# A change to a kernel

A Trainium2 kernel in Tile for eight cores. Each change is traced through the code before it is run; then its result is given, and at the end why.

## The inputs

From the reference program:

~~~python
kernel_name = 'mk_vit_tower_cls_d1_tok_img512_r4_693f46'
~~~

The reference program's inputs, by name, type and shape, before any split over the cores:

~~~text
x: bfloat16 [128, 64, 64, 128]
cls_tok: bfloat16 [1, 1, 128]
L0_tok_conv_w: bfloat16 [3, 3, 1, 128]
L0_tok_conv_b: bfloat16 [128]
L0_attn_W_proj: bfloat16 [128, 128, 4]
L0_attn_W_filt: bfloat16 [128, 128, 3]
L0_ffn_Wg: bfloat16 [128, 8]
L0_ffn_W1: bfloat16 [8, 128, 512]
L0_ffn_b1: bfloat16 [8, 512]
L0_ffn_W2: bfloat16 [8, 512, 128]
L0_ffn_b2: bfloat16 [8, 128]
L0_ffn_ln_g: bfloat16 [128]
L0_ffn_ln_b: bfloat16 [128]
L0_ffn_out_g: bfloat16 [128]
L0_ffn_out_b: bfloat16 [128]
~~~

## The kernel

This version passes the check below.

~~~python
import numpy as np
import concourse.bass as bass
import concourse.tile as tile
from concourse import mybir
from concourse.libnrt import PhysicalAddress, logical_to_physical_core_id, get_dma_mask_from_physical
BF = mybir.dt.bfloat16
F32 = mybir.dt.float32
U32 = mybir.dt.uint32
ALU = mybir.AluOpType
ACTF = mybir.ActivationFunctionType
NP_BF = mybir.dt.np(BF) if hasattr(mybir.dt, "np") else None
EPS = 1e-5
NPAIR = 8
BATCHES = [(0, 1), (2, 3), (4, 5), (6, 7)]
def input_shard_spec():
    return {"x": (("core_a", "core_b", "hbm"), None, None, None)}
def _bf16(a):
    import ml_dtypes
    return np.ascontiguousarray(np.asarray(a, np.float64).astype(np.float32).astype(ml_dtypes.bfloat16))
def _constants():
    R = np.zeros((2, 64, 3, 2, 8))
    for i in range(2):
        for dy in range(3):
            for oy in range(8):
                lo, hi = 8 * oy - 1 + dy, 8 * oy + 6 + dy
                R[i, max(lo, 0):min(hi, 63) + 1, dy, i, oy] = 1.0 / 64
    R = R.reshape(128, 48)
    t = np.arange(64)[:, None]
    w = np.pi * (2 * np.arange(64)[None, :] + 1) / 128
    C, S = np.cos(t * w), np.sin(t * w)
    def blk(m):
        z = np.zeros((128, 128))
        z[:64, :64] = m
        z[64:, 64:] = m
        return z
    fwd = np.stack([blk(C - S), blk(C), blk(-S)], 1)
    inv = np.stack([blk((C - S).T), blk(-S.T), blk(-C.T)], 1) / 64
    half = 64
    tt = np.arange(65)[:, None]
    fr = 10000.0 ** (-np.arange(half) / half)
    phi = tt * fr[None, :]
    pe = np.concatenate([np.sin(phi), np.cos(phi)], 1)
    Gr, Gi = C.T @ pe[:64], -S.T @ pe[:64]
    dup = lambda g: np.concatenate([g, g], 0).T
    G = np.stack([dup(Gr), dup(Gi - Gr), dup(Gr + Gi),
                  np.concatenate([pe[1:], pe[1:]], 0).T,
                  np.repeat(pe[:1], 128, 0).T], 1)
    ident = np.eye(128)[:, None, :]
    cb = np.concatenate([R.reshape(128, 1, 48).reshape(128, 48), ident.reshape(128, 128),
                         fwd.reshape(128, 384), inv.reshape(128, 384)], 1)
    return _bf16(cb), np.ascontiguousarray(G.reshape(128, 640).astype(np.float32))
def kernel(tc, ins, outs):
    nc = tc.nc
    out = outs[0]
    x = ins["x"]
    cb_np, G_np = _constants()
    cb_d = nc.inline_tensor(cb_np, name="const_bf")
    G_d = nc.inline_tensor(G_np, name="const_g")
    PE, ACT, DVE, POOL, SP = nc.tensor, nc.scalar, nc.vector, nc.gpsimd, nc.sync
    import contextlib
    with contextlib.ExitStack() as es:
        cpool = es.enter_context(tc.tile_pool(name="const", bufs=1))
        xpool = es.enter_context(tc.tile_pool(name="xin", bufs=8))
        wk = es.enter_context(tc.tile_pool(name="work", bufs=3))
        sm = es.enter_context(tc.tile_pool(name="small", bufs=4))
        hp = es.enter_context(tc.tile_pool(name="hT", bufs=3))
        ps_s = es.enter_context(tc.tile_pool(name="ps_s", bufs=2, space=bass.MemoryType.PSUM))
        ps_m = es.enter_context(tc.tile_pool(name="ps_m", bufs=3, space=bass.MemoryType.PSUM))
        ps_h = es.enter_context(tc.tile_pool(name="ps_h", bufs=2, space=bass.MemoryType.PSUM))
        ps_o = es.enter_context(tc.tile_pool(name="ps_o", bufs=1, space=bass.MemoryType.PSUM))
        cb = cpool.tile([128, 944], BF, name="cb")
        ACT.dma_start(out=cb[:], in_=cb_d[:, :])
        Rm = cb[:, 0:48]
        ident = cb[:, 48:176]
        fwd = [cb[:, 176 + 128 * k:176 + 128 * (k + 1)] for k in range(3)]
        inv = [cb[:, 560 + 128 * k:560 + 128 * (k + 1)] for k in range(3)]
        rows = cpool.tile([43, 128], BF, name="rows")
        ACT.dma_start(out=rows[0:9, :], in_=ins["L0_tok_conv_w"].rearrange("a b o c -> (a b o) c"))
        ACT.dma_start(out=rows[9:41, :], in_=ins["L0_ffn_b1"].rearrange("e (k c) -> (e k) c", c=128))
        ACT.dma_start(out=rows[41:42, :], in_=ins["L0_ffn_ln_g"].rearrange("(o c) -> o c", o=1))
        ACT.dma_start(out=rows[42:43, :], in_=ins["L0_ffn_ln_b"].rearrange("(o c) -> o c", o=1))
        convb = cpool.tile([1, 128], BF, name="convb")
        ACT.dma_start(out=convb[:], in_=ins["L0_tok_conv_b"].rearrange("(o c) -> o c", o=1))
        clsb = cpool.tile([128, 128], BF, name="clsb")
        ACT.dma_start(out=clsb[:], in_=ins["cls_tok"][0, 0, :].partition_broadcast(128))
        Wp = cpool.tile([128, 512], BF, name="Wp")
        ACT.dma_start(out=Wp[:], in_=ins["L0_attn_W_proj"].rearrange("w v s -> w (v s)"))
        Wf = cpool.tile([128, 384], BF, name="Wf")
        ACT.dma_start(out=Wf[:], in_=ins["L0_attn_W_filt"].rearrange("w v s -> w (v s)"))
        G = cpool.tile([128, 5, 128], F32, name="G")
        ACT.dma_start(out=G[:], in_=G_d[:, :].rearrange("p (f k) -> p f k", f=5))
        Wg = cpool.tile([128, 8], BF, name="Wg")
        ACT.dma_start(out=Wg[:], in_=ins["L0_ffn_Wg"][:, :])
        b2 = cpool.tile([8, 128], BF, name="b2")
        ACT.dma_start(out=b2[:], in_=ins["L0_ffn_b2"][:, :])
        og = cpool.tile([128, 128], BF, name="og")
        ACT.dma_start(out=og[:], in_=ins["L0_ffn_out_g"][:].partition_broadcast(128))
        ob = cpool.tile([128, 128], BF, name="ob")
        ACT.dma_start(out=ob[:], in_=ins["L0_ffn_out_b"][:].partition_broadcast(128))
        W1 = cpool.tile([128, 8, 512], BF, name="W1")
        W2 = cpool.tile([128, 8, 4, 128], BF, name="W2")
        for g in range(2):
            e0, e1 = 4 * g, 4 * g + 4
            ACT.dma_start(out=W1[:, e0:e1, :], in_=ins["L0_ffn_W1"][e0:e1].rearrange("e c h -> c e h"))
            ACT.dma_start(out=W2[:, e0:e1, :, :].rearrange("p e k d -> p (e k) d"),
                          in_=ins["L0_ffn_W2"][e0:e1].rearrange("e (k p) d -> p (e k) d", p=128))
        ones = cpool.tile([1, 128], BF, name="ones")
        DVE.memset(ones[:], 1.0)
        mhalf = cpool.tile([128, 2], F32, name="mhalf")
        DVE.memset(mhalf[:], -0.5)
        iota = cpool.tile([128, 8], F32, name="iota")
        for e in range(8):
            DVE.memset(iota[:, e:e + 1], float(e))
        tp = ps_m.tile([128, 512], F32, name="m")
        PE.matmul(tp[:, 0:43], lhsT=rows[:, :], rhs=ident[0:43, 0:43], start=True, stop=True)
        cols = cpool.tile([128, 43], F32, name="cols")
        DVE.tensor_copy(out=cols[:], in_=tp[:, 0:43])
        b1c = cols[:, 9:41]
        lng, lnb = cols[:, 41:42], cols[:, 42:43]
        cw = cols[:, 0:9].rearrange("p (a b) -> p a b", b=3)
        wk15 = cpool.tile([128, 5, 3], F32, name="wk15")
        DVE.tensor_tensor(out=wk15[:, 1, :], in0=cw[:, :, 0], in1=cw[:, :, 1], op=ALU.add)
        DVE.tensor_tensor(out=wk15[:, 2, :], in0=cw[:, :, 1], in1=cw[:, :, 2], op=ALU.add)
        DVE.tensor_tensor(out=wk15[:, 0, :], in0=wk15[:, 1, :], in1=cw[:, :, 2], op=ALU.add)
        DVE.tensor_copy(out=wk15[:, 3, :], in_=cw[:, :, 0])
        DVE.tensor_copy(out=wk15[:, 4, :], in_=cw[:, :, 2])
        diag = cpool.tile([128, 15, 128], BF, name="diag")
        for k in range(15):
            DVE.tensor_scalar(out=diag[:, k, :], in0=ident, scalar1=wk15[:, k // 3, k % 3:k % 3 + 1], scalar2=None, op0=ALU.mult)
        Wf32 = cpool.tile([128, 3, 128], F32, name="Wf32")
        DVE.tensor_copy(out=Wf32[:], in_=Wf[:].rearrange("w (v s) -> w s v", s=3))
        Ff = cpool.tile([128, 3, 3, 128], F32, name="Ff")
        Ft = cpool.tile([128, 2, 3, 128], F32, name="Ft")
        for f in range(5):
            fp = ps_m.tile([128, 512], F32, name="m")
            PE.matmul(fp[:, 0:384], lhsT=G[:, f, :], rhs=Wf32[:].rearrange("p s v -> p (s v)"), start=True, stop=True)
            src = fp[:, 0:384].rearrange("p (s v) -> p s v", s=3)
            if f < 3:
                DVE.tensor_copy(out=Ff[:, :, f, :], in_=src)
            else:
                DVE.tensor_copy(out=Ft[:, f - 3, :, :], in_=src)
        S_tiles = []
        for k in range(2):
            st = cpool.tile([128, 15, 16, 8], BF, name=f"S{k}")
            POOL.memset(st[:], 0.0)
            S_tiles.append(st)
        fin = cpool.tile([128, NPAIR, 128], BF, name="fin")
        recv = cpool.tile([128, 8, NPAIR, 128], BF, name="recv")
        Ccls = cpool.tile([128, 3, 128], BF, name="Ccls")
        def stats(src):
            st = sm.tile([128, 6], F32, name="st6")
            DVE.bn_stats(out=st[:], in_=src)
            mv = sm.tile([128, 2], F32, name="mv")
            DVE.bn_aggr(out=mv[:], in_=st[:])
            return mv
        def rsqrt(mv):
            v = sm.tile([128, 1], F32, name="ve")
            DVE.tensor_scalar(out=v[:], in0=mv[:, 1:2], scalar1=EPS, scalar2=None, op0=ALU.add)
            r = sm.tile([128, 1], F32, name="rstd")
            POOL.tensor_tensor(out=r[:], in0=v[:], in1=mhalf[:, 0:1], op=ALU.pow)
            return r
        def project(hsrc):
            mv = stats(hsrc)
            r = rsqrt(mv)
            x1 = wk.tile([128, 128], BF, name="x1")
            DVE.tensor_scalar(out=x1[:], in0=hsrc, scalar1=mv[:, 0:1], scalar2=r[:], op0=ALU.subtract, op1=ALU.mult)
            tps = ps_m.tile([128, 128], BF, name="m")
            PE.transpose(tps[:, 0:128], x1[:], ident)
            x1T = wk.tile([128, 128], BF, name="x1T")
            ACT.copy(out=x1T[:], in_=tps[:, 0:128])
            pp = ps_m.tile([128, 512], F32, name="m")
            PE.matmul(pp[:], lhsT=x1T[:], rhs=Wp[:], start=True, stop=True)
            xs = wk.tile([128, 4, 128], BF, name="xs")
            ACT.copy(out=xs[:], in_=pp[:].rearrange("p (v s) -> p s v", s=4))
            return xs
        def ffn_front(h2, nm):
            mv = stats(h2[:])
            v = sm.tile([128, 2], F32, name="ve2")
            DVE.tensor_scalar(out=v[:, 0:1], in0=mv[:, 1:2], scalar1=EPS, scalar2=None, op0=ALU.add)
            DVE.tensor_scalar(out=v[:, 1:2], in0=mv[:, 1:2], scalar1=1.0 + EPS, scalar2=EPS * EPS, op0=ALU.mult, op1=ALU.add)
            r = sm.tile([128, 2], F32, name="rstd2")
            POOL.tensor_tensor(out=r[:], in0=v[:], in1=mhalf[:], op=ALU.pow)
            xl = wk.tile([128, 128], F32, name="xl" + nm)
            DVE.tensor_scalar(out=xl[:], in0=h2[:], scalar1=mv[:, 0:1], scalar2=r[:, 0:1], op0=ALU.subtract, op1=ALU.mult)
            xh = wk.tile([128, 128], BF, name="xh")
            DVE.tensor_scalar(out=xh[:], in0=h2[:], scalar1=mv[:, 0:1], scalar2=r[:, 1:2], op0=ALU.subtract, op1=ALU.mult)
            tps = ps_m.tile([128, 128], BF, name="m")
            PE.transpose(tps[:, 0:128], xh[:], ident)
            return xl, tps
        def gates_of(xnT_cols):
            lp = ps_m.tile([128, 512], F32, name="m")
            PE.matmul(lp[:, 0:8], lhsT=xnT_cols, rhs=Wg[:], start=True, stop=True)
            lg = sm.tile([128, 8], F32, name="lg")
            DVE.tensor_copy(out=lg[:], in_=lp[:, 0:8])
            top = sm.tile([128, 8], F32, name="top")
            DVE.max(out=top[:], in_=lg[:])
            idx = sm.tile([128, 8], U32, name="idx")
            DVE.max_index(out=idx[:], in_max=top[:], in_values=lg[:])
            d = sm.tile([128, 1], F32, name="d")
            DVE.tensor_tensor(out=d[:], in0=top[:, 0:1], in1=top[:, 1:2], op=ALU.subtract)
            th = sm.tile([128, 1], F32, name="th")
            ACT.activation(out=th[:], in_=d[:], func=ACTF.Tanh, scale=0.5)
            g12 = sm.tile([128, 2], F32, name="g12")
            DVE.tensor_scalar(out=g12[:, 0:1], in0=th[:], scalar1=0.5, scalar2=0.5, op0=ALU.mult, op1=ALU.add)
            DVE.tensor_scalar(out=g12[:, 1:2], in0=th[:], scalar1=-0.5, scalar2=0.5, op0=ALU.mult, op1=ALU.add)
            idf = sm.tile([128, 2], F32, name="idf")
            DVE.tensor_copy(out=idf[:], in_=idx[:, 0:2])
            ga = sm.tile([128, 8], F32, name="ga")
            DVE.tensor_scalar(out=ga[:], in0=iota[:], scalar1=idf[:, 0:1], scalar2=g12[:, 0:1], op0=ALU.is_equal, op1=ALU.mult)
            gb = sm.tile([128, 8], F32, name="gb")
            DVE.tensor_scalar(out=gb[:], in0=iota[:], scalar1=idf[:, 1:2], scalar2=g12[:, 1:2], op0=ALU.is_equal, op1=ALU.mult)
            gt = sm.tile([128, 8], F32, name="gt")
            DVE.tensor_tensor(out=gt[:], in0=ga[:], in1=gb[:], op=ALU.add)
            gbf = sm.tile([128, 8], BF, name="gbf")
            DVE.tensor_copy(out=gbf[:], in_=gt[:])
            tps = ps_m.tile([128, 128], BF, name="m")
            PE.transpose(tps[0:8, 0:128], gbf[:], ident)
            gT = sm.tile([8, 128], BF, name="gT")
            DVE.tensor_copy(out=gT[:], in_=tps[0:8, 0:128])
            return gt, gT
        def ffn(h2s, outs_ap, nm):
            n = len(h2s)
            T = 128 * n
            xnT = wk.tile([128, T], BF, name="xnT" + nm)
            xls, gts, accs = [], [], []
            for j, h2 in enumerate(h2s):
                xl, tps = ffn_front(h2, f"{nm}{j}")
                ACT.activation(out=xnT[:, 128 * j:128 * (j + 1)], in_=tps[:, 0:128], func=ACTF.Identity, bias=lnb, scale=lng)
                xls.append(xl)
            for j in range(n):
                gt, gT = gates_of(xnT[:, 128 * j:128 * (j + 1)])
                bp = ps_m.tile([128, 512], F32, name="m")
                PE.matmul(bp[:, 0:128], lhsT=gT[:], rhs=b2[:], start=True, stop=True)
                acc = wk.tile([128, 128], F32, name=f"acc{nm}{j}")
                DVE.tensor_tensor(out=acc[:], in0=bp[:, 0:128], in1=xls[j][:], op=ALU.add)
                gts.append(gt)
                accs.append(acc)
            for e in range(8):
                hT = hp.tile([128, 4, T], BF, name="hT" + nm)
                for k2 in range(2):
                    hps = ps_h.tile([128, 2, 256], F32, name="hps")
                    for k in range(2):
                        kk = 2 * k2 + k
                        PE.matmul(hps[:, k, 0:T], lhsT=W1[:, e, 128 * kk:128 * (kk + 1)], rhs=xnT[:], start=True, stop=True)
                    for k in range(2):
                        kk = 2 * k2 + k
                        ACT.activation(out=hT[:, kk, :], in_=hps[:, k, 0:T], func=ACTF.Gelu_apprx_tanh, bias=b1c[:, 4 * e + kk:4 * e + kk + 1], scale=1.0)
                op = ps_o.tile([128, 2, 128], F32, name="o")
                for j in range(n):
                    for k in range(4):
                        PE.matmul(op[:, j, :], lhsT=hT[:, k, 128 * j:128 * (j + 1)], rhs=W2[:, e, k, :], start=(k == 0), stop=(k == 3))
                for j in range(n):
                    acc = accs[j]
                    DVE.scalar_tensor_tensor(out=acc[:], in0=op[:, j, :], scalar=gts[j][:, e:e + 1], in1=acc[:], op0=ALU.mult, op1=ALU.add)
            for j in range(n):
                acc = accs[j]
                hb = wk.tile([128, 128], F32, name="hb")
                POOL.tensor_tensor(out=hb[:], in0=h2s[j][:], in1=ob[:], op=ALU.add)
                mv = stats(acc[:])
                r = rsqrt(mv)
                u = wk.tile([128, 128], F32, name="u")
                DVE.tensor_scalar(out=u[:], in0=acc[:], scalar1=mv[:, 0:1], scalar2=r[:], op0=ALU.subtract, op1=ALU.mult)
                u2 = wk.tile([128, 128], F32, name="u2")
                DVE.tensor_tensor(out=u2[:], in0=u[:], in1=og[:], op=ALU.mult)
                DVE.tensor_tensor(out=outs_ap[j], in0=u2[:], in1=hb[:], op=ALU.add)
        fin_cls = cpool.tile([128, 128], BF, name="fin_cls")
        hc = cpool.tile([128, 128], F32, name="hc")
        DVE.tensor_copy(out=hc[:], in_=clsb[:])
        xs = project(hc[:])
        yc = xs[:, 0, :]
        for i in range(3):
            DVE.tensor_tensor(out=Ccls[:, i, :], in0=Ft[:, 0, i, :], in1=yc, op=ALU.mult)
            z = wk.tile([128, 128], F32, name="zc")
            DVE.tensor_tensor(out=z[:], in0=Ft[:, 1, i, :], in1=yc, op=ALU.mult)
            yn = wk.tile([128, 128], F32, name="ycn")
            DVE.tensor_tensor(out=yn[:], in0=z[:], in1=xs[:, i + 1, :], op=ALU.mult)
            yc = yn[:]
        h2c = cpool.tile([128, 128], F32, name="h2c")
        DVE.tensor_tensor(out=h2c[:], in0=hc[:], in1=yc, op=ALU.add)
        def front(p):
            S = S_tiles[p % 2]
            for q in range(4):
                xt = xpool.tile([128, 16, 128], BF, name="xt")
                SP.dma_start(out=xt[:], in_=x[2 * p:2 * p + 2, :, 16 * q:16 * q + 16, :].rearrange("i y x c -> (i y) x c"))
                sp = ps_s.tile([128, 2, 9, 16], F32, name="sp")
                for o in range(2):
                    for xi in range(8):
                        seg = 1 if xi == 0 else (2 if xi == 7 else 0)
                        PE.matmul(sp[:, o, 3 * seg:3 * seg + 3, :].rearrange("p a b -> p (a b)"), lhsT=xt[:, 8 * o + xi, :], rhs=Rm,
                                  start=(xi in (0, 1, 7)), stop=(xi in (0, 6, 7)))
                ACT.copy(out=S[:, 0:9, :, 2 * q:2 * q + 2].rearrange("p s k o -> p s o k"),
                         in_=sp[:].rearrange("p o s k -> p s o k"))
            POOL.tensor_copy(out=S[:, 9:12, :, 1:8], in_=S[:, 6:9, :, 0:7])
            POOL.tensor_copy(out=S[:, 12:15, :, 0:7], in_=S[:, 3:6, :, 1:8])
            hps = ps_m.tile([128, 512], F32, name="m")
            PE.matmul(hps[:, 0:128], lhsT=ones[:], rhs=convb[:], start=True, stop=False)
            for k in range(15):
                PE.matmul(hps[:, 0:128], lhsT=S[:, k, :, :].rearrange("p a b -> p (a b)"), rhs=diag[:, k, :], start=False, stop=(k == 14))
            h = wk.tile([128, 128], F32, name="h")
            ACT.copy(out=h[:], in_=hps[:, 0:128])
            xs = project(hps[:, 0:128])
            y = xs[:, 0, :]
            h2 = wk.tile([128, 128], F32, name=f"h2_{p % 2}")
            for i in range(3):
                yf = ps_m.tile([128, 512], F32, name="m")
                for f in range(3):
                    PE.matmul(yf[:, 128 * f:128 * (f + 1)], lhsT=fwd[f], rhs=y, start=True, stop=True)
                kf = wk.tile([128, 3, 128], BF, name="kf")
                DVE.tensor_tensor(out=kf[:], in0=yf[:, 0:384].rearrange("p (f v) -> p f v", f=3), in1=Ff[:, i, :, :], op=ALU.mult)
                zp = ps_m.tile([128, 512], F32, name="m")
                PE.matmul(zp[:, 0:128], lhsT=ident, rhs=Ccls[:, i, :], start=True, stop=False)
                for f in range(3):
                    PE.matmul(zp[:, 0:128], lhsT=inv[f], rhs=kf[:, f, :], start=False, stop=(f == 2))
                if i < 2:
                    yt = wk.tile([128, 128], BF, name="yt")
                    DVE.tensor_tensor(out=yt[:], in0=zp[:, 0:128], in1=xs[:, i + 1, :], op=ALU.mult)
                    y = yt[:]
                else:
                    yl = wk.tile([128, 128], F32, name="yl")
                    DVE.tensor_tensor(out=yl[:], in0=zp[:, 0:128], in1=xs[:, 3, :], op=ALU.mult)
                    POOL.tensor_tensor(out=h2[:], in0=yl[:], in1=h[:], op=ALU.add)
            return h2
        ffn([h2c], [fin_cls[:]], "c")
        nb = len(BATCHES)
        with tc.collective(replica_groups=[list(range(8))], shared_outs=[recv[:]], sems=nb) as cc:
            for b, pairs in enumerate(BATCHES):
                h2s = [front(p) for p in pairs]
                ffn(h2s, [fin[:, p, :] for p in pairs], "")
                p0, p1 = pairs[0], pairs[-1] + 1
                for arm in tc.SwitchCoreId([mybir.EngineType.Pool], n=128):
                    r = arm.logical % 8
                    root = logical_to_physical_core_id(arm.logical - r, arm.node_id_4)
                    pa = PhysicalAddress.from_phys(root, node_id=arm.node_id_4)
                    mask = get_dma_mask_from_physical(arm.pa.phys, root)
                    if r:
                        cc.remote_dma(recv[:, r, p0:p1, :], fin[:, p0:p1, :], remote_sem=cc.sems[b],
                                      pid=pa.pnc, routing_id=pa.rid, dma_engine_mask=mask)
                    else:
                        if b == 0:
                            cc.wait_entry_barrier(synchronizes=[recv[:]])
                            POOL.dma_start(out=out[:, 0, :], in_=fin_cls[:])
                        total = 0
                        for s in range(1, 8):
                            sp_ = logical_to_physical_core_id(arm.logical + s, arm.node_id_4)
                            total += bin(get_dma_mask_from_physical(sp_, root)).count("1")
                        for p in pairs:
                            POOL.dma_start(out=out[2 * p:2 * p + 2, 1:65, :], in_=fin[:, p, :])
                        cc.wait_inc(cc.sems[b], total, acquire=[recv[:]])
                        for p in pairs:
                            for i in range(2):
                                POOL.dma_start(
                                    out=out[:, 1:65, :].rearrange("(r m) t c -> m t r c", r=8)[2 * p + i, :, 1:8, :],
                                    in_=recv[64 * i:64 * (i + 1), 1:8, p, :])
~~~

## The check

Each version is built for the chip and then run in the instruction-level simulator with its race detector on. The run must end, and the outputs must be finite and agree with the reference within bounds. A version can fail by a data race, a semaphore race, a deadlock, NaN or inf, wrong values, a read of memory that it has not written, or a refusal by the build. The simulator fills memory that was never written with NaN and refuses most reads of bytes that still belong to an earlier tile. Tile gives a tile its slot at its first write; tiles of one tag take their slots in the order in which the code first writes them, while other ready work may be reordered; a deadlock over slots is found when the kernel is built.

## Change 1, to the kernel above

~~~diff
--- before.py
+++ after.py
@@ -1,6 +1,6 @@
+import contextlib
 import numpy as np
 import concourse.bass as bass
-import concourse.tile as tile
 from concourse import mybir
 from concourse.libnrt import PhysicalAddress, logical_to_physical_core_id, get_dma_mask_from_physical
 BF = mybir.dt.bfloat16
@@ -8,10 +8,10 @@
 U32 = mybir.dt.uint32
 ALU = mybir.AluOpType
 ACTF = mybir.ActivationFunctionType
-NP_BF = mybir.dt.np(BF) if hasattr(mybir.dt, "np") else None
 EPS = 1e-5
 NPAIR = 8
-BATCHES = [(0, 1), (2, 3), (4, 5), (6, 7)]
+BATCHES = [(0,), (1, 2), (3, 4), (5, 6), (7,)]
+SHIFT = 0.25
 def input_shard_spec():
     return {"x": (("core_a", "core_b", "hbm"), None, None, None)}
 def _bf16(a):
@@ -57,10 +57,9 @@
     cb_d = nc.inline_tensor(cb_np, name="const_bf")
     G_d = nc.inline_tensor(G_np, name="const_g")
     PE, ACT, DVE, POOL, SP = nc.tensor, nc.scalar, nc.vector, nc.gpsimd, nc.sync
-    import contextlib
     with contextlib.ExitStack() as es:
         cpool = es.enter_context(tc.tile_pool(name="const", bufs=1))
-        xpool = es.enter_context(tc.tile_pool(name="xin", bufs=8))
+        xpool = es.enter_context(tc.tile_pool(name="xin", bufs=22))
         wk = es.enter_context(tc.tile_pool(name="work", bufs=3))
         sm = es.enter_context(tc.tile_pool(name="small", bufs=4))
         hp = es.enter_context(tc.tile_pool(name="hT", bufs=3))
@@ -68,31 +67,41 @@
         ps_m = es.enter_context(tc.tile_pool(name="ps_m", bufs=3, space=bass.MemoryType.PSUM))
         ps_h = es.enter_context(tc.tile_pool(name="ps_h", bufs=2, space=bass.MemoryType.PSUM))
         ps_o = es.enter_context(tc.tile_pool(name="ps_o", bufs=1, space=bass.MemoryType.PSUM))
+        xq = {}
+        def load_pair(p):
+            for q in range(4):
+                xt = xpool.tile([128, 16, 128], BF, name="xt")
+                SP.dma_start(out=xt[:], in_=x[2 * p:2 * p + 2, :, 16 * q:16 * q + 16, :].rearrange("i y x c -> (i y) x c"))
+                xq[p, q] = xt
         cb = cpool.tile([128, 944], BF, name="cb")
         ACT.dma_start(out=cb[:], in_=cb_d[:, :])
+        load_pair(0)
         Rm = cb[:, 0:48]
         ident = cb[:, 48:176]
         fwd = [cb[:, 176 + 128 * k:176 + 128 * (k + 1)] for k in range(3)]
         inv = [cb[:, 560 + 128 * k:560 + 128 * (k + 1)] for k in range(3)]
-        rows = cpool.tile([43, 128], BF, name="rows")
+        rows = cpool.tile([11, 128], BF, name="rows")
         ACT.dma_start(out=rows[0:9, :], in_=ins["L0_tok_conv_w"].rearrange("a b o c -> (a b o) c"))
-        ACT.dma_start(out=rows[9:41, :], in_=ins["L0_ffn_b1"].rearrange("e (k c) -> (e k) c", c=128))
-        ACT.dma_start(out=rows[41:42, :], in_=ins["L0_ffn_ln_g"].rearrange("(o c) -> o c", o=1))
-        ACT.dma_start(out=rows[42:43, :], in_=ins["L0_ffn_ln_b"].rearrange("(o c) -> o c", o=1))
+        ACT.dma_start(out=rows[9:10, :], in_=ins["L0_ffn_ln_g"].rearrange("(o c) -> o c", o=1))
+        ACT.dma_start(out=rows[10:11, :], in_=ins["L0_ffn_ln_b"].rearrange("(o c) -> o c", o=1))
         convb = cpool.tile([1, 128], BF, name="convb")
         ACT.dma_start(out=convb[:], in_=ins["L0_tok_conv_b"].rearrange("(o c) -> o c", o=1))
-        clsb = cpool.tile([128, 128], BF, name="clsb")
-        ACT.dma_start(out=clsb[:], in_=ins["cls_tok"][0, 0, :].partition_broadcast(128))
         Wp = cpool.tile([128, 512], BF, name="Wp")
         ACT.dma_start(out=Wp[:], in_=ins["L0_attn_W_proj"].rearrange("w v s -> w (v s)"))
         Wf = cpool.tile([128, 384], BF, name="Wf")
         ACT.dma_start(out=Wf[:], in_=ins["L0_attn_W_filt"].rearrange("w v s -> w (v s)"))
         G = cpool.tile([128, 5, 128], F32, name="G")
         ACT.dma_start(out=G[:], in_=G_d[:, :].rearrange("p (f k) -> p f k", f=5))
+        clsb = cpool.tile([128, 128], BF, name="clsb")
+        ACT.dma_start(out=clsb[:], in_=ins["cls_tok"][0, 0, :].partition_broadcast(128))
         Wg = cpool.tile([128, 8], BF, name="Wg")
         ACT.dma_start(out=Wg[:], in_=ins["L0_ffn_Wg"][:, :])
-        b2 = cpool.tile([8, 128], BF, name="b2")
-        ACT.dma_start(out=b2[:], in_=ins["L0_ffn_b2"][:, :])
+        b1r = cpool.tile([1, 8, 512], BF, name="b1r")
+        ACT.dma_start(out=b1r[:], in_=ins["L0_ffn_b1"].rearrange("(o e) h -> o e h", o=1))
+        b2 = cpool.tile([16, 2, 128], BF, name="b2")
+        DVE.memset(b2[:], 0.0)
+        for j in range(2):
+            ACT.dma_start(out=b2[8 * j:8 * j + 8, j, :], in_=ins["L0_ffn_b2"][:, :])
         og = cpool.tile([128, 128], BF, name="og")
         ACT.dma_start(out=og[:], in_=ins["L0_ffn_out_g"][:].partition_broadcast(128))
         ob = cpool.tile([128, 128], BF, name="ob")
@@ -101,22 +110,32 @@
         W2 = cpool.tile([128, 8, 4, 128], BF, name="W2")
         for g in range(2):
             e0, e1 = 4 * g, 4 * g + 4
-            ACT.dma_start(out=W1[:, e0:e1, :], in_=ins["L0_ffn_W1"][e0:e1].rearrange("e c h -> c e h"))
-            ACT.dma_start(out=W2[:, e0:e1, :, :].rearrange("p e k d -> p (e k) d"),
-                          in_=ins["L0_ffn_W2"][e0:e1].rearrange("e (k p) d -> p (e k) d", p=128))
+            SP.dma_start(out=W1[:, e0:e1, :], in_=ins["L0_ffn_W1"][e0:e1].rearrange("e c h -> c e h"))
+        load_pair(1)
+        for g in range(2):
+            e0, e1 = 4 * g, 4 * g + 4
+            SP.dma_start(out=W2[:, e0:e1, :, :].rearrange("p e k d -> p (e k) d"),
+                         in_=ins["L0_ffn_W2"][e0:e1].rearrange("e (k p) d -> p (e k) d", p=128))
+        load_pair(2)
+        ACT.preload_act_table(ACTF.Gelu_apprx_tanh)
         ones = cpool.tile([1, 128], BF, name="ones")
         DVE.memset(ones[:], 1.0)
-        mhalf = cpool.tile([128, 2], F32, name="mhalf")
-        DVE.memset(mhalf[:], -0.5)
+        ones_s = cpool.tile([1, 128], BF, name="ones_s")
+        DVE.memset(ones_s[:], 1.0 / (128 * SHIFT))
+        mhalf = cpool.tile([128, 4], F32, name="mhalf")
+        POOL.memset(mhalf[:], -0.5)
         iota = cpool.tile([128, 8], F32, name="iota")
-        for e in range(8):
-            DVE.memset(iota[:, e:e + 1], float(e))
+        POOL.iota(iota[:], pattern=[[1, 8]], base=0, channel_multiplier=0, allow_small_or_imprecise_dtypes=True)
+        S_tiles = []
+        for k in range(2):
+            st = cpool.tile([128, 15, 16, 8], BF, name=f"S{k}")
+            POOL.memset(st[:, 9:15], 0.0)
+            S_tiles.append(st)
         tp = ps_m.tile([128, 512], F32, name="m")
-        PE.matmul(tp[:, 0:43], lhsT=rows[:, :], rhs=ident[0:43, 0:43], start=True, stop=True)
-        cols = cpool.tile([128, 43], F32, name="cols")
-        DVE.tensor_copy(out=cols[:], in_=tp[:, 0:43])
-        b1c = cols[:, 9:41]
-        lng, lnb = cols[:, 41:42], cols[:, 42:43]
+        PE.matmul(tp[:, 0:11], lhsT=rows[:, :], rhs=ident[0:11, 0:11], start=True, stop=True)
+        cols = cpool.tile([128, 11], F32, name="cols")
+        DVE.tensor_copy(out=cols[:], in_=tp[:, 0:11])
+        lng, lnb = cols[:, 9:10], cols[:, 10:11]
         cw = cols[:, 0:9].rearrange("p (a b) -> p a b", b=3)
         wk15 = cpool.tile([128, 5, 3], F32, name="wk15")
         DVE.tensor_tensor(out=wk15[:, 1, :], in0=cw[:, :, 0], in1=cw[:, :, 1], op=ALU.add)
@@ -127,6 +146,8 @@
         diag = cpool.tile([128, 15, 128], BF, name="diag")
         for k in range(15):
             DVE.tensor_scalar(out=diag[:, k, :], in0=ident, scalar1=wk15[:, k // 3, k % 3:k % 3 + 1], scalar2=None, op0=ALU.mult)
+        identf = cpool.tile([128, 128], F32, name="identf")
+        DVE.tensor_copy(out=identf[:], in_=ident)
         Wf32 = cpool.tile([128, 3, 128], F32, name="Wf32")
         DVE.tensor_copy(out=Wf32[:], in_=Wf[:].rearrange("w (v s) -> w s v", s=3))
         Ff = cpool.tile([128, 3, 3, 128], F32, name="Ff")
@@ -136,16 +157,33 @@
             PE.matmul(fp[:, 0:384], lhsT=G[:, f, :], rhs=Wf32[:].rearrange("p s v -> p (s v)"), start=True, stop=True)
             src = fp[:, 0:384].rearrange("p (s v) -> p s v", s=3)
             if f < 3:
-                DVE.tensor_copy(out=Ff[:, :, f, :], in_=src)
+                ACT.copy(out=Ff[:, :, f, :], in_=src)
             else:
-                DVE.tensor_copy(out=Ft[:, f - 3, :, :], in_=src)
-        S_tiles = []
-        for k in range(2):
-            st = cpool.tile([128, 15, 16, 8], BF, name=f"S{k}")
-            POOL.memset(st[:], 0.0)
-            S_tiles.append(st)
+                ACT.copy(out=Ft[:, f - 3, :, :], in_=src)
+        bg = cpool.tile([128, 1], F32, name="bg")
+        DVE.scalar_tensor_tensor(out=bg[:], in0=lnb, scalar=1.0 / SHIFT, in1=lng, op0=ALU.mult, op1=ALU.subtract)
+        bgm = cpool.tile([128, 128], F32, name="bgm")
+        DVE.memset(bgm[:], 1.0 / 128)
+        DVE.tensor_scalar(out=bgm[:], in0=bgm[:], scalar1=bg[:], scalar2=None, op0=ALU.mult)
+        bgb = cpool.tile([128, 128], BF, name="bgb")
+        DVE.tensor_copy(out=bgb[:], in_=bgm[:])
+        W1f = cpool.tile([128, 8, 512], BF, name="W1f")
+        def fold_w1(e):
+            up = ps_m.tile([128, 512], F32, name="m")
+            PE.matmul(up[:], lhsT=bgb[:], rhs=W1[:, e, :], start=True, stop=False)
+            PE.matmul(up[:], lhsT=ones_s[:], rhs=b1r[:, e, :], start=False, stop=True)
+            DVE.scalar_tensor_tensor(out=W1f[:, e, :], in0=W1[:, e, :], scalar=lng, in1=up[:], op0=ALU.mult, op1=ALU.add)
+        Wg32 = cpool.tile([128, 8], F32, name="Wg32")
+        DVE.tensor_copy(out=Wg32[:], in_=Wg[:])
+        gp = ps_m.tile([128, 512], F32, name="m")
+        PE.matmul(gp[:, 0:8], lhsT=bgm[:], rhs=Wg32[:], start=True, stop=True)
+        Wgf = cpool.tile([128, 8], F32, name="Wgf")
+        DVE.scalar_tensor_tensor(out=Wgf[:], in0=Wg32[:], scalar=lng, in1=gp[:, 0:8], op0=ALU.mult, op1=ALU.add)
+        Wgh = cpool.tile([128, 2, 8], BF, name="Wgh")
+        DVE.tensor_copy(out=Wgh[:, 0, :], in_=Wgf[:])
+        DVE.tensor_tensor(out=Wgh[:, 1, :], in0=Wgf[:], in1=Wgh[:, 0, :], op=ALU.subtract)
         fin = cpool.tile([128, NPAIR, 128], BF, name="fin")
-        recv = cpool.tile([128, 8, NPAIR, 128], BF, name="recv")
+        recv = cpool.tile([128, NPAIR, 8, 128], BF, name="recv")
         Ccls = cpool.tile([128, 3, 128], BF, name="Ccls")
         def stats(src):
             st = sm.tile([128, 6], F32, name="st6")
@@ -173,115 +211,102 @@
             xs = wk.tile([128, 4, 128], BF, name="xs")
             ACT.copy(out=xs[:], in_=pp[:].rearrange("p (v s) -> p s v", s=4))
             return xs
-        def ffn_front(h2, nm):
-            mv = stats(h2[:])
+        def ffn_front(h2, xnT, nm):
+            mv = stats(h2)
             v = sm.tile([128, 2], F32, name="ve2")
             DVE.tensor_scalar(out=v[:, 0:1], in0=mv[:, 1:2], scalar1=EPS, scalar2=None, op0=ALU.add)
             DVE.tensor_scalar(out=v[:, 1:2], in0=mv[:, 1:2], scalar1=1.0 + EPS, scalar2=EPS * EPS, op0=ALU.mult, op1=ALU.add)
             r = sm.tile([128, 2], F32, name="rstd2")
-            POOL.tensor_tensor(out=r[:], in0=v[:], in1=mhalf[:], op=ALU.pow)
-            xl = wk.tile([128, 128], F32, name="xl" + nm)
-            DVE.tensor_scalar(out=xl[:], in0=h2[:], scalar1=mv[:, 0:1], scalar2=r[:, 0:1], op0=ALU.subtract, op1=ALU.mult)
+            POOL.tensor_tensor(out=r[:], in0=v[:], in1=mhalf[:, 0:2], op=ALU.pow)
+            nb = sm.tile([128, 1], F32, name="nb")
+            DVE.tensor_scalar(out=nb[:], in0=mv[:, 0:1], scalar1=r[:, 1:2], scalar2=-SHIFT, op0=ALU.mult, op1=ALU.add)
             xh = wk.tile([128, 128], BF, name="xh")
-            DVE.tensor_scalar(out=xh[:], in0=h2[:], scalar1=mv[:, 0:1], scalar2=r[:, 1:2], op0=ALU.subtract, op1=ALU.mult)
+            DVE.tensor_scalar(out=xh[:], in0=h2, scalar1=r[:, 1:2], scalar2=nb[:], op0=ALU.mult, op1=ALU.subtract)
             tps = ps_m.tile([128, 128], BF, name="m")
             PE.transpose(tps[:, 0:128], xh[:], ident)
-            return xl, tps
-        def gates_of(xnT_cols):
+            ACT.copy(out=xnT, in_=tps[:, 0:128])
+            xl = wk.tile([128, 128], F32, name="xl" + nm)
+            DVE.tensor_scalar(out=xl[:], in0=h2, scalar1=mv[:, 0:1], scalar2=r[:, 0:1], op0=ALU.subtract, op1=ALU.mult)
+            return xl
+        def gates_of(xnTs):
+            n = len(xnTs)
             lp = ps_m.tile([128, 512], F32, name="m")
-            PE.matmul(lp[:, 0:8], lhsT=xnT_cols, rhs=Wg[:], start=True, stop=True)
-            lg = sm.tile([128, 8], F32, name="lg")
-            DVE.tensor_copy(out=lg[:], in_=lp[:, 0:8])
-            top = sm.tile([128, 8], F32, name="top")
-            DVE.max(out=top[:], in_=lg[:])
-            idx = sm.tile([128, 8], U32, name="idx")
-            DVE.max_index(out=idx[:], in_max=top[:], in_values=lg[:])
-            d = sm.tile([128, 1], F32, name="d")
-            DVE.tensor_tensor(out=d[:], in0=top[:, 0:1], in1=top[:, 1:2], op=ALU.subtract)
-            th = sm.tile([128, 1], F32, name="th")
-            ACT.activation(out=th[:], in_=d[:], func=ACTF.Tanh, scale=0.5)
-            g12 = sm.tile([128, 2], F32, name="g12")
-            DVE.tensor_scalar(out=g12[:, 0:1], in0=th[:], scalar1=0.5, scalar2=0.5, op0=ALU.mult, op1=ALU.add)
-            DVE.tensor_scalar(out=g12[:, 1:2], in0=th[:], scalar1=-0.5, scalar2=0.5, op0=ALU.mult, op1=ALU.add)
-            idf = sm.tile([128, 2], F32, name="idf")
-            DVE.tensor_copy(out=idf[:], in_=idx[:, 0:2])
-            ga = sm.tile([128, 8], F32, name="ga")
-            DVE.tensor_scalar(out=ga[:], in0=iota[:], scalar1=idf[:, 0:1], scalar2=g12[:, 0:1], op0=ALU.is_equal, op1=ALU.mult)
-            gb = sm.tile([128, 8], F32, name="gb")
-            DVE.tensor_scalar(out=gb[:], in0=iota[:], scalar1=idf[:, 1:2], scalar2=g12[:, 1:2], op0=ALU.is_equal, op1=ALU.mult)
-            gt = sm.tile([128, 8], F32, name="gt")
-            DVE.tensor_tensor(out=gt[:], in0=ga[:], in1=gb[:], op=ALU.add)
-            gbf = sm.tile([128, 8], BF, name="gbf")
-            DVE.tensor_copy(out=gbf[:], in_=gt[:])
-            tps = ps_m.tile([128, 128], BF, name="m")
-            PE.transpose(tps[0:8, 0:128], gbf[:], ident)
-            gT = sm.tile([8, 128], BF, name="gT")
-            DVE.tensor_copy(out=gT[:], in_=tps[0:8, 0:128])
+            for j, xt_ in enumerate(xnTs):
+                for k in range(2):
+                    PE.matmul(lp[:, 8 * j:8 * j + 8], lhsT=xt_, rhs=Wgh[:, k, :], start=(k == 0), stop=(k == 1))
+            lg = sm.tile([128, 2, 8], F32, name="lg")
+            DVE.tensor_copy(out=lg[:, 0:n, :].rearrange("p j e -> p (j e)"), in_=lp[:, 0:8 * n])
+            top = sm.tile([128, 2, 8], F32, name="top")
+            idx = sm.tile([128, 2, 8], U32, name="idx")
+            for j in range(n):
+                DVE.max(out=top[:, j, :], in_=lg[:, j, :])
+                DVE.max_index(out=idx[:, j, :], in_max=top[:, j, :], in_values=lg[:, j, :])
+            d = sm.tile([128, 2], F32, name="d")
+            DVE.tensor_tensor(out=d[:, 0:n], in0=top[:, 0:n, 0], in1=top[:, 0:n, 1], op=ALU.subtract)
+            th = sm.tile([128, 2], F32, name="th")
+            ACT.activation(out=th[:, 0:n], in_=d[:, 0:n], func=ACTF.Tanh, scale=0.5)
+            g12 = sm.tile([128, 2, 2], F32, name="g12")
+            DVE.tensor_scalar(out=g12[:, 0:n, 0], in0=th[:, 0:n], scalar1=0.5, scalar2=0.5, op0=ALU.mult, op1=ALU.add)
+            DVE.tensor_scalar(out=g12[:, 0:n, 1], in0=th[:, 0:n], scalar1=-0.5, scalar2=0.5, op0=ALU.mult, op1=ALU.add)
+            sh = [128, n, 2, 8]
+            eq = sm.tile([128, 2, 2, 8], F32, name="eq")
+            DVE.tensor_tensor(out=eq[:, 0:n], in0=idx[:, 0:n, 0:2].unsqueeze(3).broadcast_to(sh),
+                              in1=iota[:].unsqueeze(1).unsqueeze(1).broadcast_to(sh), op=ALU.is_equal)
+            ga = sm.tile([128, 2, 2, 8], F32, name="ga")
+            DVE.tensor_tensor(out=ga[:, 0:n], in0=eq[:, 0:n], in1=g12[:, 0:n, :].unsqueeze(3).broadcast_to(sh), op=ALU.mult)
+            gt = sm.tile([128, 2, 8], F32, name="gt")
+            DVE.tensor_tensor(out=gt[:, 0:n], in0=ga[:, 0:n, 0, :], in1=ga[:, 0:n, 1, :], op=ALU.add)
+            tps = ps_m.tile([128, 512], F32, name="m")
+            PE.transpose(tps[0:8 * n, 0:128], gt[:, 0:n, :].rearrange("p j e -> p (j e)"), identf[:])
+            gT = sm.tile([16, 128], BF, name="gT")
+            ACT.copy(out=gT[0:8 * n, :], in_=tps[0:8 * n, 0:128])
             return gt, gT
-        def ffn(h2s, outs_ap, nm):
+        def acc_init(gT, n, j, xl, nm):
+            bp = ps_m.tile([128, 512], F32, name="m")
+            PE.matmul(bp[:, 0:128], lhsT=gT[0:8 * n, :], rhs=b2[0:8 * n, j, :], start=True, stop=True)
+            acc = wk.tile([128, 128], F32, name=f"acc{nm}")
+            DVE.tensor_tensor(out=acc[:], in0=bp[:, 0:128], in1=xl[:], op=ALU.add)
+            return acc
+        def finish(acc, h2, dst):
+            hb = wk.tile([128, 128], F32, name="hb")
+            POOL.tensor_tensor(out=hb[:], in0=h2, in1=ob[:], op=ALU.add)
+            mv = stats(acc[:])
+            r = rsqrt(mv)
+            u = wk.tile([128, 128], F32, name="u")
+            DVE.scalar_tensor_tensor(out=u[:], in0=acc[:], scalar=mv[:, 0:1], in1=og[:], op0=ALU.subtract, op1=ALU.mult)
+            DVE.scalar_tensor_tensor(out=dst, in0=u[:], scalar=r[:], in1=hb[:], op0=ALU.mult, op1=ALU.add)
+        def ffn_pre(h2s, xnT):
+            n = len(h2s)
+            xls = [ffn_front(h2[:], xnT[:, 128 * j:128 * (j + 1)], str(j)) for j, h2 in enumerate(h2s)]
+            gt, gT = gates_of([xnT[:, 128 * j:128 * (j + 1)] for j in range(n)])
+            accs = [acc_init(gT, n, j, xls[j], str(j)) for j in range(n)]
+            return h2s, xnT, gt, accs
+        def ffn(state, pairs):
+            h2s, xnT, gt, accs = state
             n = len(h2s)
             T = 128 * n
-            xnT = wk.tile([128, T], BF, name="xnT" + nm)
-            xls, gts, accs = [], [], []
-            for j, h2 in enumerate(h2s):
-                xl, tps = ffn_front(h2, f"{nm}{j}")
-                ACT.activation(out=xnT[:, 128 * j:128 * (j + 1)], in_=tps[:, 0:128], func=ACTF.Identity, bias=lnb, scale=lng)
-                xls.append(xl)
-            for j in range(n):
-                gt, gT = gates_of(xnT[:, 128 * j:128 * (j + 1)])
-                bp = ps_m.tile([128, 512], F32, name="m")
-                PE.matmul(bp[:, 0:128], lhsT=gT[:], rhs=b2[:], start=True, stop=True)
-                acc = wk.tile([128, 128], F32, name=f"acc{nm}{j}")
-                DVE.tensor_tensor(out=acc[:], in0=bp[:, 0:128], in1=xls[j][:], op=ALU.add)
-                gts.append(gt)
-                accs.append(acc)
+            G2 = 512 // T
             for e in range(8):
-                hT = hp.tile([128, 4, T], BF, name="hT" + nm)
-                for k2 in range(2):
-                    hps = ps_h.tile([128, 2, 256], F32, name="hps")
-                    for k in range(2):
-                        kk = 2 * k2 + k
-                        PE.matmul(hps[:, k, 0:T], lhsT=W1[:, e, 128 * kk:128 * (kk + 1)], rhs=xnT[:], start=True, stop=True)
-                    for k in range(2):
-                        kk = 2 * k2 + k
-                        ACT.activation(out=hT[:, kk, :], in_=hps[:, k, 0:T], func=ACTF.Gelu_apprx_tanh, bias=b1c[:, 4 * e + kk:4 * e + kk + 1], scale=1.0)
+                hT = hp.tile([128, 4, 256], BF, name="hT")
+                for k2 in range(4 // G2):
+                    hps = ps_h.tile([128, 512], F32, name="hps")
+                    for k in range(G2):
+                        kk = G2 * k2 + k
+                        PE.matmul(hps[:, T * k:T * (k + 1)], lhsT=W1f[:, e, 128 * kk:128 * (kk + 1)], rhs=xnT[:], start=True, stop=True)
+                    ACT.activation(out=hT[:, G2 * k2:G2 * (k2 + 1), 0:T], in_=hps[:].rearrange("p (k t) -> p k t", k=G2), func=ACTF.Gelu_apprx_tanh)
                 op = ps_o.tile([128, 2, 128], F32, name="o")
                 for j in range(n):
                     for k in range(4):
                         PE.matmul(op[:, j, :], lhsT=hT[:, k, 128 * j:128 * (j + 1)], rhs=W2[:, e, k, :], start=(k == 0), stop=(k == 3))
                 for j in range(n):
                     acc = accs[j]
-                    DVE.scalar_tensor_tensor(out=acc[:], in0=op[:, j, :], scalar=gts[j][:, e:e + 1], in1=acc[:], op0=ALU.mult, op1=ALU.add)
+                    DVE.scalar_tensor_tensor(out=acc[:], in0=op[:, j, :], scalar=gt[:, j, e:e + 1], in1=acc[:], op0=ALU.mult, op1=ALU.add)
             for j in range(n):
-                acc = accs[j]
-                hb = wk.tile([128, 128], F32, name="hb")
-                POOL.tensor_tensor(out=hb[:], in0=h2s[j][:], in1=ob[:], op=ALU.add)
-                mv = stats(acc[:])
-                r = rsqrt(mv)
-                u = wk.tile([128, 128], F32, name="u")
-                DVE.tensor_scalar(out=u[:], in0=acc[:], scalar1=mv[:, 0:1], scalar2=r[:], op0=ALU.subtract, op1=ALU.mult)
-                u2 = wk.tile([128, 128], F32, name="u2")
-                DVE.tensor_tensor(out=u2[:], in0=u[:], in1=og[:], op=ALU.mult)
-                DVE.tensor_tensor(out=outs_ap[j], in0=u2[:], in1=hb[:], op=ALU.add)
-        fin_cls = cpool.tile([128, 128], BF, name="fin_cls")
-        hc = cpool.tile([128, 128], F32, name="hc")
-        DVE.tensor_copy(out=hc[:], in_=clsb[:])
-        xs = project(hc[:])
-        yc = xs[:, 0, :]
-        for i in range(3):
-            DVE.tensor_tensor(out=Ccls[:, i, :], in0=Ft[:, 0, i, :], in1=yc, op=ALU.mult)
-            z = wk.tile([128, 128], F32, name="zc")
-            DVE.tensor_tensor(out=z[:], in0=Ft[:, 1, i, :], in1=yc, op=ALU.mult)
-            yn = wk.tile([128, 128], F32, name="ycn")
-            DVE.tensor_tensor(out=yn[:], in0=z[:], in1=xs[:, i + 1, :], op=ALU.mult)
-            yc = yn[:]
-        h2c = cpool.tile([128, 128], F32, name="h2c")
-        DVE.tensor_tensor(out=h2c[:], in0=hc[:], in1=yc, op=ALU.add)
+                finish(accs[j], h2s[j][:], fin[:, pairs[j], :])
         def front(p):
             S = S_tiles[p % 2]
             for q in range(4):
-                xt = xpool.tile([128, 16, 128], BF, name="xt")
-                SP.dma_start(out=xt[:], in_=x[2 * p:2 * p + 2, :, 16 * q:16 * q + 16, :].rearrange("i y x c -> (i y) x c"))
+                xt = xq.pop((p, q))
                 sp = ps_s.tile([128, 2, 9, 16], F32, name="sp")
                 for o in range(2):
                     for xi in range(8):
@@ -318,36 +343,90 @@
                 else:
                     yl = wk.tile([128, 128], F32, name="yl")
                     DVE.tensor_tensor(out=yl[:], in0=zp[:, 0:128], in1=xs[:, 3, :], op=ALU.mult)
-                    POOL.tensor_tensor(out=h2[:], in0=yl[:], in1=h[:], op=ALU.add)
+                    DVE.tensor_tensor(out=h2[:], in0=yl[:], in1=h[:], op=ALU.add)
             return h2
-        ffn([h2c], [fin_cls[:]], "c")
+        def front_batch(pairs):
+            xnT = wk.tile([128, 128 * len(pairs)], BF, name=f"xnT{len(pairs)}")
+            return ffn_pre([front(p) for p in pairs], xnT)
+        fin_cls = cpool.tile([128, 128], BF, name="fin_cls")
+        h2c = cpool.tile([128, 128], F32, name="h2c")
+        def cls_front():
+            hc = cpool.tile([128, 128], F32, name="hc")
+            DVE.tensor_copy(out=hc[:], in_=clsb[:])
+            xs = project(hc[:])
+            yc = xs[:, 0, :]
+            for i in range(3):
+                DVE.tensor_tensor(out=Ccls[:, i, :], in0=Ft[:, 0, i, :], in1=yc, op=ALU.mult)
+                z = wk.tile([128, 128], F32, name="zc")
+                DVE.tensor_tensor(out=z[:], in0=Ft[:, 1, i, :], in1=yc, op=ALU.mult)
+                yn = wk.tile([128, 128], F32, name="ycn")
+                DVE.tensor_tensor(out=yn[:], in0=z[:], in1=xs[:, i + 1, :], op=ALU.mult)
+                yc = yn[:]
+            DVE.tensor_tensor(out=h2c[:], in0=hc[:], in1=yc, op=ALU.add)
+        def cls_ffn():
+            xnT = cpool.tile([128, 128], BF, name="xnTc")
+            xl = ffn_front(h2c[:], xnT[:], "c")
+            gt, gT = gates_of([xnT[:]])
+            acc = acc_init(gT, 1, 0, xl, "c")
+            hps = ps_m.tile([128, 512], F32, name="m")
+            for e in range(8):
+                for k in range(4):
+                    PE.matmul(hps[:, 4 * e + k:4 * e + k + 1], lhsT=W1f[:, e, 128 * k:128 * (k + 1)], rhs=xnT[:, 0:1], start=True, stop=True)
+            hT = sm.tile([128, 8, 4], F32, name="hTc")
+            ACT.activation(out=hT[:].rearrange("p e k -> p (e k)"), in_=hps[:, 0:32], func=ACTF.Gelu_apprx_tanh)
+            hg = sm.tile([128, 8, 4], BF, name="hgc")
+            DVE.tensor_tensor(out=hg[:], in0=hT[:], in1=gt[:, 0, :].unsqueeze(2).broadcast_to([128, 8, 4]), op=ALU.mult)
+            hgr = cpool.tile([128, 32, 128], BF, name="hgr")
+            POOL.tensor_copy(out=hgr[:], in_=hg[:].rearrange("p e k -> p (e k)").unsqueeze(2).broadcast_to([128, 32, 128]))
+            op = ps_m.tile([128, 512], F32, name="m")
+            for ek in range(32):
+                PE.matmul(op[:, 0:128], lhsT=hgr[:, ek, :], rhs=W2[:, ek // 4, ek % 4, :], start=(ek == 0), stop=(ek == 31))
+            acc2 = wk.tile([128, 128], F32, name="acc2c")
+            DVE.tensor_tensor(out=acc2[:], in0=op[:, 0:128], in1=acc[:], op=ALU.add)
+            finish(acc2, h2c[:], fin_cls[:])
         nb = len(BATCHES)
+        v_in = out[:, 1:65, :].rearrange("(r m) t c -> m t r c", r=8)
+        POOLE, SPE = mybir.EngineType.Pool, mybir.EngineType.SP
+        loaded = 3
         with tc.collective(replica_groups=[list(range(8))], shared_outs=[recv[:]], sems=nb) as cc:
-            for b, pairs in enumerate(BATCHES):
-                h2s = [front(p) for p in pairs]
-                ffn(h2s, [fin[:, p, :] for p in pairs], "")
+            def exchange(b, stores):
+                pairs = BATCHES[b]
                 p0, p1 = pairs[0], pairs[-1] + 1
-                for arm in tc.SwitchCoreId([mybir.EngineType.Pool], n=128):
+                for arm in tc.SwitchCoreId([POOLE, SPE], n=128):
                     r = arm.logical % 8
                     root = logical_to_physical_core_id(arm.logical - r, arm.node_id_4)
                     pa = PhysicalAddress.from_phys(root, node_id=arm.node_id_4)
-                    mask = get_dma_mask_from_physical(arm.pa.phys, root)
                     if r:
-                        cc.remote_dma(recv[:, r, p0:p1, :], fin[:, p0:p1, :], remote_sem=cc.sems[b],
-                                      pid=pa.pnc, routing_id=pa.rid, dma_engine_mask=mask)
-                    else:
-                        if b == 0:
-                            cc.wait_entry_barrier(synchronizes=[recv[:]])
-                            POOL.dma_start(out=out[:, 0, :], in_=fin_cls[:])
+                        mask = get_dma_mask_from_physical(arm.pa.phys, root)
+                        for p in pairs:
+                            cc.remote_dma(recv[:, p, r, :], fin[:, p, :], remote_sem=cc.sems[b],
+                                          pid=pa.pnc, routing_id=pa.rid, dma_engine_mask=mask)
+                        continue
+                    if b == 0:
+                        cc.wait_entry_barrier(synchronizes=[recv[:]])
+                        SP.dma_start(out=out[:, 0, :], in_=fin_cls[:])
+                    for p in pairs:
+                        SP.dma_start(out=out[2 * p:2 * p + 2, 1:65, :], in_=fin[:, p, :])
+                    for sb in stores:
                         total = 0
                         for s in range(1, 8):
-                            sp_ = logical_to_physical_core_id(arm.logical + s, arm.node_id_4)
-                            total += bin(get_dma_mask_from_physical(sp_, root)).count("1")
-                        for p in pairs:
-                            POOL.dma_start(out=out[2 * p:2 * p + 2, 1:65, :], in_=fin[:, p, :])
-                        cc.wait_inc(cc.sems[b], total, acquire=[recv[:]])
-                        for p in pairs:
+                            src = logical_to_physical_core_id(arm.logical + s, arm.node_id_4)
+                            total += bin(get_dma_mask_from_physical(src, root)).count("1") * len(BATCHES[sb])
+                        cc.wait_inc(cc.sems[sb], total, acquire=[recv[:]])
+                        for p in BATCHES[sb]:
                             for i in range(2):
-                                POOL.dma_start(
-                                    out=out[:, 1:65, :].rearrange("(r m) t c -> m t r c", r=8)[2 * p + i, :, 1:8, :],
-                                    in_=recv[64 * i:64 * (i + 1), 1:8, p, :])
+                                SP.dma_start(out=v_in[2 * p + i, :, 1:8, :], in_=recv[64 * i:64 * (i + 1), p, 1:8, :])
+            cls_front()
+            state = front_batch(BATCHES[0])
+            for e in range(8):
+                fold_w1(e)
+            for b in range(nb):
+                while loaded < NPAIR and loaded <= (BATCHES[b + 2][-1] if b + 2 < nb else NPAIR):
+                    load_pair(loaded)
+                    loaded += 1
+                nxt = front_batch(BATCHES[b + 1]) if b + 1 < nb else None
+                ffn(state, BATCHES[b])
+                if b == 0:
+                    cls_ffn()
+                state = nxt
+                exchange(b, ([b - 1] if b else []) + ([b] if b == nb - 1 else []))
~~~

### Trace

1. The hunks in order.
- Imports move. `BATCHES` becomes five batches (1,2,2,2,1 pairs). `SHIFT = 0.25` is new.
- `xin` goes from 8 to 22 slots. `load_pair` issues the x loads ahead on SP.
- `rows` shrinks to 11 partitions. `b1r` is new, and `b2` becomes a zero-padded [16,2,128].
- W1/W2 loads move to SP. An activation-table preload, a POOL `iota` and a partial `S` memset are added.
- `bgm`, `bgb`, `W1f`, `Wgh` fold the layer norm into the weights. `recv` becomes [128, pair, core, 128].
- `ffn_front`, `gates_of`, `acc_init`, `finish`, `ffn` are rewritten and batched.
- `cls_front`/`cls_ffn` are new. `exchange` uses Pool and SP, one remote DMA per pair, with the remote data drained one batch late.

2. Is the fold exact? `nb` = mean·r − 0.25 and `xh` = h2·r − nb, so xh = x̂ + 0.25. With U the row-constant `up`, the product is ΣW1·lng·x̂ + 0.25·ΣW1·lng + U·(Σx̂ + 32). Σx̂ is 0, and U must equal (ΣW1·(lnb − 0.25·lng) + b1)/32. `bg` = 4·lnb − lng, `bgm` = bg/128 and `ones_s` = 1/32 give exactly that. Dropping the Gelu bias is therefore right. Extra bf16 rounding in `W1f` and `bgb` is of the order of the rounding of W1 itself. The gate uses `Wgh` as high plus low parts, so the folded gate weight loses little.

3. Gates for n = 2. `lp` takes columns 0:8 with start then stop, then 8:16 with a new start. The first group is finished before the second start clears the bank's bits, and a clear leaves data in place. `eq` compares U32 `idx` with F32 `iota` over [2,2,8]. VectorE converts integers to fp32, and 0..7 are exact. The patterns have three free dimensions, the number that `s3s3d3_tt` carries. `gt` sums the two choices.

4. Is the fp32 transpose legal? `PE.transpose(tps[0:8 * n, 0:128], ..., identf[:])` has fp32 input, identity and output, matching the PSUM rule that a transpose writes the input dtype. `gT[0:16]` against `b2[0:16, j, :]` has rows 8j..8j+7 filled and the others zero from `DVE.memset(b2[:], 0.0)`, so only pair j's gates contribute. For n = 1 only rows 0:8 are used.

5. `ffn` shapes. At T = 128, G2 = 4: one `hps` bank is filled by four matmuls and one Gelu writes `hT[:, 0:4, 0:128]`. At T = 256, G2 = 2: two banks, two Gelus. The matmuls read only `hT[:, k, 0:128n]`, so the unwritten half at n = 1 is never read.

6. `cls_ffn`. All 128 cls rows are equal, so `xnT[:, 0:1]` stands for all. The 32 single-column matmuls fill `hps[:, 0:32]`. `hg` multiplies by the gate, `hgr` repeats it, and 32 accumulated matmuls give the gated sum. `W1f` is written by all eight `fold_w1` calls before `ffn` and `cls_ffn`. `fin_cls` is finished before `exchange(0)` stores it.

7. Unwritten memory in `S`? Only 9:15 is cleared. `ACT.copy(out=S[:, 0:9, :, 2 * q:2 * q + 2]...` for q = 0..3 covers every column of 0:9. The shifted copies leave column 0 of 9:12 and column 7 of 12:15 at zero. Nothing is read early.

8. Do x slots deadlock? Before the loop 12 tiles exist and pair 0 is consumed. b = 0 loads pairs 3 and 4 (20 tiles). b = 1 loads 5 and 6 (28 tiles), after the code for `front` of 0, 1, 2 has released 12. b = 2 loads 7, and b = 3 none. Tile 22 reuses pair 0's first slot, already consumed. `front_batch(BATCHES[b + 1])` always finds its pairs loaded.

9. Other slots. `h2_0` and `h2_1` hold at most batch b and b+1, two of three slots. `acc0`/`acc1` likewise. `gt` holds batch 0, batch 1 and cls, three of four. In `front`, conv `hps`, `tps`, `pp` share three `m` slots, and `hps` needs only earlier consumers to end. PSUM stays at 2+3+2+1 = 8 banks.

10. Semaphores. A sender issues one DMA per pair, each adding its mask's popcount; `total` multiplies by `len(BATCHES[sb])`. The waits are on sem 0 in exchange 1, 1 in 2, 2 in 3, then 3 and 4 in 4, each once and for the full sum. The senders' arms hold no `cc.wait_inc`, so these waits close no cross-core cycle. Remote writes to `recv[:, p, r, :]` are disjoint from the earlier pairs the root reads.

11. Does the SP read in the root follow the wait? `cc.wait_inc(..., acquire=[recv[:]])` marks `recv` before `SP.dma_start(... in_=recv[...])`, and Tile orders the two by that tile. The inside of `wait_inc` is not printed. Source and destination are [64,7,128] on both sides.

12. Space, in bytes per partition with 32-byte rounding. Constants: 16,256 up to `ob`; W1 and W2 16,384; ones to S 8,256; cols to Ft 13,696; bg to Wgh 9,088; fin, recv, Ccls 19,200; cls tiles with `hgr` 9,728: 92,608. `xin` 22·4,096 = 90,112. `work` 3·11,264 = 33,792. `small` about 5,120, `hT` 6,144. The total is about 227,776.

13. Is that too much? The active partition is 229,376, leaving 1,600. The Trainium skill's SBUF page subtracts 16 KiB as a SWDGE descriptor ring, which would leave 212,992 and refuse this sum. Every `POOL.dma_start` has moved to SP, but `cc.remote_dma` may still use Pool. Whether the builder reserves the ring here is not printed. 22 is the largest count that fits the active size (23 would not), so the count is consistent with that limit. This stays open.

14. Weighing. Arithmetic, slots, semaphores and written bytes close. The riskiest new access is SP's read of `recv`, closed by `acquire=[recv[:]]`. The one real threat is a refusal for space if 16 KiB is withheld. The forecast is a narrow pass, with refusal by the build as the alternative.

Verdict before the run: it passes the check (chance of passing: 60 in 100).

### Result

The version was refused by the build.

~~~text
ValueError: Not enough space for pool "work" with 33 kb per partition, max_allocated=0 in MemoryType.SB. There was 29.40625 kb per partition left
Pool allocated at kernel.py:78
~~~

## Trying a fix

Step 13 found it: 29.40625 KiB left before `work` asks 33 implies about 208 KiB usable, some 160 bytes beyond step 12's sums aside. `small` and `hT` need 11 more. The deficit, 14.59375 KiB, comes from `xin` at 22; four 4 KiB slots fewer cover it.

~~~diff
--- before.py
+++ after.py
@@ -60,5 +60,5 @@
     with contextlib.ExitStack() as es:
         cpool = es.enter_context(tc.tile_pool(name="const", bufs=1))
-        xpool = es.enter_context(tc.tile_pool(name="xin", bufs=22))
+        xpool = es.enter_context(tc.tile_pool(name="xin", bufs=18))
         wk = es.enter_context(tc.tile_pool(name="work", bufs=3))
         sm = es.enter_context(tc.tile_pool(name="small", bufs=4))
~~~

With 18 slots, 45.40625 KiB remain for 33 + 5 + 6 = 44, a margin of 1.40625 KiB. Prefetch survives: tiles 18 and 19 reuse pair 0, tiles 20 to 27 reuse tiles 2 to 9, tiles 28 to 31 reuse 10 to 13, all consumed earlier in code, so no slot deadlock. The refusal hid everything later: the preload, `POOL.iota`, the fp32 transpose and the two-engine arms have yet to be tested. A pass is likelier than not. Chance of passing: 77 in 100.

The patched version passed the check.

The pass confirms that 18 `xin` slots fit and build, and that the parts the refusal hid pass together; none was tested alone, and the patched version was not run on a chip. The patch cures the fault. It gives up four slots of load-ahead: tiles 18 and 19 now wait for pair 0's tiles, and 20 and 21 for tiles 2 and 3.

## Why change 1 failed

The pools have to fit together in the usable part of a partition. The rule comes from the size account on the Trainium skill's SBUF page: on trn2, 16 KiB of the active 224 KiB is held for DMA descriptors, and the account sets no condition on the queues that the kernel's own DMAs use. In the first kernel `bufs=8` took 32,768 bytes for `xin`, against 90,112 after the change, and `const` had no `W1f`, `b1r` or `hgr`, 8,192 bytes each, so these lines had ample room.

On a chip. The build refuses this version, so no program exists and nothing reaches a chip.

The trace in hindsight. Step 13 went wrong. Step 12's pool sums recount correctly, and step 13 names the figure that refuses them, "would leave 212,992 and refuse this sum". It then leaves the question open, noting that `POOL.dma_start` moved to SP and that `cc.remote_dma` may still use Pool, as if the scratch were held back only when a kernel issues such DMAs. The SBUF page gives about 208 KiB usable on trn2 without that condition. The total of 227,776 exceeds it by 14,784 bytes, too much for a small miscount to close.

"22 is the largest count that fits the active size" is true arithmetic (1,600 bytes remain, a slot needs 4,096), but it was read as evidence for the limit. A count written in the code shows nothing about what the builder accepts. Step 14 then gave the better-supported outcome second place.

Steps 10 and 11 speak of waits in the root. `cc.wait_inc` by default only declares a count; the later SP reads of `recv`, named in `acquire=`, wait for it. Their conclusion stands, and the patched version passed with these lines unchanged.

To carry over. When a change raises `bufs` of a pool with large tiles or adds large constants, add up every pool per partition against about 208 KiB on trn2, the figure after the 16 KiB descriptor scratch. Do not assume that moving DMAs off the Pool queue frees that scratch.
